# A change to a kernel

A Trainium2 kernel in raw Bass. Each change is traced through the code before it is run; then its result is given, and at the end why.

## The inputs

From the reference program:

~~~python
kernel_name = 'mk_seq_preln_d1_jaxref_r8_11cc29'
~~~

The reference program's inputs, by name, type and shape:

~~~text
L0_attn_x: float32 [4, 256, 512]
L0_attn_in_proj_w: float32 [18560, 512]
L0_attn_conv_w: float32 [10240, 1, 4]
L0_attn_conv_b: float32 [10240]
L0_attn_dt_bias: float32 [128]
L0_attn_A_log: float32 [128]
L0_attn_D: float32 [128]
L0_attn_norm_w: float32 [8192]
L0_attn_out_proj_w: float32 [512, 8192]
L0_ffn_w1: float32 [1792, 512]
L0_ffn_w1_scale: float32 [14, 4]
L0_ffn_w3: float32 [1792, 512]
L0_ffn_w3_scale: float32 [14, 4]
L0_ffn_w2: float32 [512, 1792]
L0_ffn_w2_scale: float32 [4, 14]
~~~

## The kernel

This version passes the check below. Parts that the changes do not touch are left out, as marked.

~~~python
from contextlib import ExitStack
import concourse.bass as bass
from concourse import mybir
F32 = mybir.dt.float32
F32R = mybir.dt.float32r
BF16 = mybir.dt.bfloat16
ALU = mybir.AluOpType
ACT = mybir.ActivationFunctionType
AX = mybir.AxisListType.X
P = 128
B, S, HID = 4, 256, 512
H, HD, N, G, K = 128, 64, 128, 8, 4
INTER = H * HD
TOK = B * S
HALF = TOK // 2
TT = TOK // P
KD = HID // P
TILES = INTER // P
TPG = TILES // G
PAR = K + 3
FF = 1792
FC = 256
# ... lines 23 to 28 left out
class Tally:
    def __init__(self, sem, start, step, window=0):
        self.sem, self.start, self.step, self.win = sem, start, step, window
    def at(self, g, j, n):
        return g * (TPG * self.step + self.win) + j * self.step + (self.start + n)
    def window(self, g, n):
        return g * (TPG * self.step + self.win) + (TPG * self.step + self.start + n)
def over_tiles(eng, step, window):
    with eng.Fori(0, G - 1) as g:
        with eng.Fori(0, TPG // 2 - 1) as p:
            step(g, 2 * p, 0, True, True, True)
            step(g, 2 * p + 1, 1, True, True, True)
        step(g, TPG - 2, 0, True, True, True)
        step(g, TPG - 1, 1, True, True, False)
        window(g, True)
    with eng.Fori(0, TPG // 2 - 1) as p:
        step(G - 1, 2 * p, 0, True, True, True)
        step(G - 1, 2 * p + 1, 1, True, True, True)
    step(G - 1, TPG - 2, 0, True, False, True)
    step(G - 1, TPG - 1, 1, False, False, False)
    window(G - 1, False)
BLOCKS = [(t, kk) for t in range(TT) for kk in range(2)]
LAST_BLOCKS = [(0, 0), (1, 0), (2, 0), (0, 1), (1, 1), (2, 1)] + BLOCKS[6:]
# ... lines 52 to 58 left out
def mamba_ffn(nc, x, win, wdt, par, parbc, dt_bias, a_log, wout, w1, w3, w2, s1, s3, s2, out):
    rows = nc.dram_tensor("rows", (H, 2, PARTS, B, P), BF16, kind="Internal").ap()
    faded = nc.dram_tensor("faded", (H, HALF), F32, kind="Internal").ap()
    with ExitStack() as ctx:
# ... lines 63 to 66 left out
        xhi = sb("xhi", [P, KD, TOK], F32R)
        xlo = sb("xlo", [P, KD, TOK], F32R)
        gated = sb("gated", [P, TPG, TOK])
        resid = sb("resid", [P, TT, HID])
# ... lines 71 to 76 left out
        g_hi = sb("g_hi", [P, 2, 4, P], F32R)
        g_lo = sb("g_lo", [P, 2, 4, P], F32R)
        v = sb("v", [P, 2, HALF])
        hs = sb("hs", [P, 2, TOK])
        gate = sb("gate", [P, 2, TOK])
# ... lines 82 to 90 left out
        sq = sb("sq", [P, HALF])
        after, bias_bc, nega_bc = [sq[:, i * P:(i + 1) * P] for i in range(3)]
        sqacc = sb("sqacc", [P, TOK])
# ... lines 94 to 103 left out
        rg = sb("rg", [P, TT])
# ... lines 105 to 116 left out
        fh = flat[:, 3 * TOK:4 * TOK].rearrange("p (a f) -> p a f", a=4)
        s1_sb, s3_sb, s2_sb = [xdt[:, i, 0:NFC * 8].rearrange("p (c n k) -> p c n k", c=NFC, n=2) for i in range(3)]
        up_hi = [w_hi[:, :, :, :].rearrange("p a b f -> p (a b) f"), wo_hi[:, 0:4, :]]
        up_lo = [w_lo[:, :, :, :].rearrange("p a b f -> p (a b) f"), wo_lo[:, 0:4, :]]
# ... lines 121 to 130 left out
        proj = [bank("proj0"), bank("proj1")]
        decay = [ctx.enter_context(nc.psum_tensor(f"decay{z}", [P, 2 * HALF], F32)) for z in range(2)]
        diff = [decay[0][:, 0:HALF], decay[0][:, HALF:2 * HALF]]
        ypair = ctx.enter_context(nc.psum_tensor("y", [P, 2 * HALF], F32))
        ybank = [ypair[:, 0:HALF], ypair[:, HALF:2 * HALF]]
# ... lines 136 to 146 left out
        n1 = {k: sem(f"norm1_{k}") for k in ("var", "rstd", "x", "turned", "upper", "lower")}
        n2 = {k: sem(f"norm2_{k}") for k in ("var", "rstd", "x", "turned", "upper", "lower")}
# ... lines 149 to 180 left out
        taken = Tally(sem("proj_taken"), 8, 4, 4)
        tap = Tally(sem("tap_done"), 6, 2, 4)
        convs = Tally(sem("conv_inner"), 12, 4, 8)
        tanh = Tally(sem("tanh_done"), 8, 4, 4)
# ... lines 185 to 193 left out
        ysum = Tally(sem("y_summed"), 2, 2)
        gdone = Tally(sem("gated_done"), 2, 2)
        sqs = Tally(sem("squares_done"), 0, 2)
        sacc = Tally(sem("squares_added"), 2, 2)
# ... lines 198 to 204 left out
        zeroed = Tally(sem("squares_zeroed"), 1, 0, 1)
        ghi = Tally(sem("g_upper"), 1, 0, 16)
        glo = Tally(sem("g_lower"), 2, 0, 16)
# ... lines 208 to 214 left out
        f_lod = sem("ffn_w_lower")
        f_gu = sem("ffn_gu_ready")
        f_th = sem("ffn_tanh")
        f_h = sem("ffn_h_quantised")
        f_chain = sem("ffn_vector_chain")
        f_tr = sem("ffn_h_transposed")
        f_hth = sem("ffn_hT_upper")
        f_htl = sem("ffn_hT_lower")
        f_y = sem("ffn_y_ready")
        f_acc = sem("ffn_y_added")
        block = ctx.enter_context(nc.Block())
        def halves(t, h):
# ... lines 227 to 232 stand in the diff
        def _(sp):
            for t in range(0, TT, 2):
                sp.dma_start(resid[:, t, :], x[t * P:(t + 1) * P, :]).then_inc(s_x[t], 16)
            sp.dma_start(wdt_raw, wdt).then_inc(s_wdt, 16)
            sp.dma_start(bias_bc, dt_bias.partition_broadcast(P)).then_inc(s_par, 16)
            def load_pair(n, before):
# ... lines 239 to 244 left out
            def load_rows(t, par_):
                for z in range(2):
                    for head in range(2):
                        first = 32 * (2 * z + head)
                        src = rows[bass.ds(2 * t + head, 1), z, :, :, :]
                        sp.dma_start(row_r[first:first + PARTS, par_, :], src.rearrange("a k b l -> (a k) (b l)"))\
                            .then_inc(s_rowq[par_], 16)
                        sp.dma_start(row_l[first + PARTS:first + PARTS + PARTS * B, par_, :],
                                     src.rearrange("a k b l -> (a k b) l")).then_inc(s_rowq[par_], 16)
            def load_fade(t):
                for head in range(2):
                    sp.dma_start(fade_l[:, head, :], faded[bass.ds(2 * t + head, 1), :]
# ... lines 257 to 274 left out
            def step(g, j, par_, nxt, nxt2, ahead):
# ... lines 276 to 284 left out
            def window(g, nxt):
                if nxt:
                    load_pair(9 * g + 11, split.window(g, 0))
# ... lines 288 to 290 left out
            def load_ffn(c, first):
                for w, src in enumerate((w1, w3, w2)):
                    if not first:
                        sp.wait_ge(f_hid, 3 * c + w - 2)
                        sp.wait_ge(f_lod, 3 * c + w - 2)
# ... lines 296 to 303 left out
            for t in range(TT):
                sp.wait_ge(f_acc, TT * (NFC - 1) + t + 3)
                sp.dma_start(out[t * P:(t + 1) * P, :], resid[:, t, :]).then_inc(s_out, 16)
            sp.wait_ge(s_out, 16 * TT)
        @block.gpsimd
        def _(pool):
            e = nc.gpsimd
            pool.sem_inc(gdone.sem, 2)
            pool.sem_inc(sacc.sem, 2)
            pool.sem_inc(glo.sem, 2)
# ... lines 314 to 342 left out
            e.memset(sqacc[:, :], 0.0).then_inc(zeroed.sem, 1)
            pool.wait_ge(s_wdt_split, 1)
            e.tensor_tensor(wo_lo[:, 0, :], wdt_raw, wo_hi[:, 0, :].bitcast(F32), ALU.subtract)\
                .then_inc(s_wdt_split, 1)
            def split_piece(slot, i, parts):
                pool.wait_ge(upper.sem, parts + (i + 1))
                e.tensor_tensor(w_lo[:, slot, i, :], w_raw[:, i, :],
                                w_hi[:, slot, i, :].bitcast(F32), ALU.subtract).then_inc(split.sem, 1)
# ... lines 351 to 356 left out
            e.tensor_tensor(rem, acum, parts[:, 0, :], ALU.subtract).then_inc(s_rest[0], 1)
            pool.wait_ge(s_rest[0], 1)
            pool.wait_ge(s_part[1], 1)
            e.tensor_tensor(parts[:, 2, :], rem, parts[:, 1, :], ALU.subtract).then_inc(s_part[2], 1)
            split_pair(1, 4)
            def weigh_past(g, j):
                pool.wait_ge(s_fade, (32 * TPG) * g + 32 * j + 32)
                pool.wait_ge(cbd.sem, cbd.at(g, 0, 0))
                pool.wait_ge(yready.sem, yready.at(g, j, 0))
                e.tensor_tensor(M[:, 4:6, :], fade_l[:, :, :], cb[:, 1:2, :].broadcast_to([P, 2, HALF]), ALU.mult)\
                    .then_inc(pdone.sem, 1)
            weigh_past(0, 0)
            def lower(g, i, nxt):
                t, kk = (BLOCKS if nxt else LAST_BLOCKS)[i]
                pool.wait_ge(ghi.sem, ghi.window(g, i + 1))
                if i == 0 and not nxt:
                    pool.wait_ge(gdone.sem, gdone.at(g, 4, 0))
                if i == (0 if nxt else 3):
                    pool.wait_ge(gdone.sem, gdone.window(g, 0))
                pool.wait_ge(gused.sem, gused.window(g, i - 1))
                e.tensor_tensor(g_lo[:, i % 2, :, :], gated[:, 4 * kk:4 * kk + 4, t * P:(t + 1) * P],
                                g_hi[:, i % 2, :, :].bitcast(F32), ALU.subtract).then_inc(glo.sem, 1)
            def step(g, j, par_, nxt, nxt2, ahead):
                if nxt2:
                    split_pair(par_, split.at(g, j, 0))
                pool.wait_ge(wohi.sem, wohi.at(g, j, 1))
                e.tensor_tensor(wo_lo[:, bass.ds(j, 1), :].rearrange("p a f -> p (a f)"), wo_raw[:, :],
                                wo_hi[:, bass.ds(j, 1), :].rearrange("p a f -> p (a f)").bitcast(F32),
# ... lines 385 to 416 stand in the diff
                    if i == (3 if nxt else 4):
                        pool.wait_ge(rdone.sem, rdone.window(g, 1))
                        e.tensor_tensor(rg[:, :], rg[:, :], minus_half[:, :], ALU.pow).then_inc(rroot.sem, 1)
                    if i in (8, 10) and nxt:
                        split_piece(1, i // 10, split.window(g, 0))
                    if not nxt:
                        if i == 5 or (i > 5 and i % 2 == 0):
                            done = i // 2 - 2
                            roots(n2, TT + done + 1, done + 1, done, 1)
                        if i == 5:
                            pool.wait_ge(s_ffs, 48)
                        if i in (5, 9):
                            dequantise(0, i // 8)
                        if i in (7, 11):
                            ffn_lower(0, 0, i // 8)
                if nxt:
                    weigh_past(g + 1, 0)
                if not nxt:
                    for t in range(TT - 2, TT):
                        roots(n2, TT + t + 1, t + 1, t, 1)
            def dequantise(c, w):
                sc = (s1_sb, s3_sb, s2_sb)[w]
                pool.wait_ge(f_ld[w], 16 * c + 16)
                if w < 2:
                    raw = f_raw[w].rearrange("p k (n f) -> p n k f", n=2)
                    scale = sc[:, bass.ds(c, 1), :, :].rearrange("p a n k -> p (a n) k")
                else:
                    raw = f_raw[w].rearrange("p k (n f) -> p k n f", n=4)
                    scale = sc[:, bass.ds(c, 1), :, :].rearrange("p a k n -> p (a k) n")
                shape = list(raw.shape)
                e.tensor_tensor(raw, raw, scale.unsqueeze(3).broadcast_to(shape), ALU.mult).then_inc(f_deq, 1)
            def ffn_lower(c, par_, w):
                pool.wait_ge(f_hid, 3 * c + w + 1)
                e.tensor_tensor(f_split(up_lo, down_lo, par_, w), f_raw[w],
                                f_split(up_hi, down_hi, par_, w).bitcast(F32), ALU.subtract).then_inc(f_lod, 1)
# ... lines 452 to 460 left out
        def _(act):
            e = nc.scalar
            act.sem_inc(ghi.sem, 1)
            for t in range(1, TT, 2):
                act.dma_start(resid[:, t, :], x[t * P:(t + 1) * P, :]).then_inc(s_x[t], 16)
# ... lines 466 to 468 left out
            def x_upper(n, t):
                act.wait_ge(n["turned"], t + 1)
                e.copy(xhi[:, :, t * P:(t + 1) * P],
                       turned_to(n, t)[:, :].rearrange("p (k f) -> p k f", k=KD)).then_inc(n["upper"], 1)
# ... lines 473 to 486 left out
            for h in range(2):
                act.wait_ge(s_dtp, h + 1)
                e.copy(halves(dt_heads, h), ybank[h][:, :]).then_inc(s_dtc, 1)
# ... lines 490 to 501 left out
            def hs_tanh(dst, h, ntaken):
                act.wait_ge(taken.sem, ntaken)
                e.activation(halves(dst, h), v[:, h, :], ACT.Tanh).then_inc(tanh.sem, 1)
            def gate_tanh(dst, h, nready, banks=proj):
                act.wait_ge(ready.sem, nready)
                e.activation(halves(dst, h), banks[h][:, :], ACT.Tanh, scale=0.5).then_inc(tanh.sem, 1)
# ... lines 508 to 510 left out
            e.activation(dtq, dte, ACT.Tanh, scale=0.5).then_inc(s_th, 1)
            act.wait_ge(s_th, 1)
            e.activation(dte, dte, ACT.Exp, scale=-1.0).then_inc(s_exp, 1)
# ... lines 514 to 519 left out
            for h in range(2):
                e.copy(halves(acum, h), ybank[h][:, :]).then_inc(s_cumread, 1)
# ... lines 522 to 555 left out
            def bounded(g, j, z):
                act.wait_ge(dready.sem, dready.at(g, j, z + 1))
                e.activation(decay[z][:, :], decay[z][:, :], ACT.Relu, scale=-1.0).then_inc(dbound.sem, 1)
            def exponential(g, j, z):
                act.wait_ge(dbound.sem, dbound.at(g, j, z + 1))
                e.activation(decay[z][:, :], decay[z][:, :], ACT.Exp, scale=-1.0).then_inc(edone.sem, 1)
# ... lines 562 to 567 left out
            def g_upper(g, i, nxt):
                t, kk = (BLOCKS if nxt else LAST_BLOCKS)[i]
                if i == 0 and not nxt:
                    act.wait_ge(gdone.sem, gdone.at(g, 4, 0))
                if i == (0 if nxt else 3):
                    act.wait_ge(gdone.sem, gdone.window(g, 0))
                act.wait_ge(gused.sem, gused.window(g, i - 1))
                act.wait_ge(glo.sem, glo.window(g, i - 1))
                e.copy(g_hi[:, i % 2, :, :], gated[:, 4 * kk:4 * kk + 4, t * P:(t + 1) * P]).then_inc(ghi.sem, 1)
            def step(g, j, par_, nxt, nxt2, ahead):
# ... lines 578 to 580 left out
                if nxt2:
# ... lines 582 to 585 left out
                e.activation(wo_raw[:, :], wo_raw[:, :], ACT.Copy,
                             scale=par_sb[:, bass.ds(TPG * g + j, 1), K + 2:K + 3].rearrange("p a b -> p (a b)"))\
# ... lines 588 to 591 left out
                e.copy(wo_hi[:, bass.ds(j, 1), :].rearrange("p a f -> p (a f)"), wo_raw[:, :])\
                    .then_inc(wohi.sem, 1)
                if not nxt2:
                    for i in range(2) if nxt else (2,):
                        g_upper(g, i, False)
                if nxt:
                    act.wait_ge(gdone.sem, gdone.at(g, j, 0))
                    hs_tanh(hs[:, 1 - par_, :], 0, taken.at(g, j, 1))
                if ahead:
                    bounded(g, j + 1, 0)
                if nxt:
                    hs_tanh(hs[:, 1 - par_, :], 1, taken.at(g, j, 2))
                if ahead:
                    bounded(g, j + 1, 1)
                if nxt:
                    gate_tanh(gate[:, 1 - par_, :], 0, ready.at(g, j, 3))
                if ahead:
                    exponential(g, j + 1, 0)
# ... lines 610 to 623 stand in the diff
                    bc_tile(g + 1, 0, ready.window(g, 0), taken.window(g, 0), silu.window(g, 0))
                if nxt:
                    g_upper(g, 0, nxt)
                    g_upper(g, 1, nxt)
                    bc_tile(g + 1, 1, ready.window(g, 0), taken.window(g, 0), silu.window(g, 0),
                            lambda: g_upper(g, 2, nxt))
                for i in range(3 if nxt else 4, 16):
                    g_upper(g, i, nxt)
                    if i == 7 and nxt:
                        upper_pair(1, 9 * g + 11)
                    if not nxt:
                        if i in (6, 10):
# ... lines 636 to 656 stand in the diff
                    act.wait_ge(f_tr, TT * c + t + 3)
                    act.wait_ge(f_y, TT * c + t + 1)
                    e.copy(ht_hi[:, t % 2, :, :], diff[t % 2][:, 0:FC].rearrange("p (a f) -> p a f", a=2))\
                        .then_inc(f_hth, 1)
                for t in range(TT):
                    if t < TT - 1:
                        tanh_half(c, t + 1)
                    elif nxt:
                        tanh_half(c + 1, 0)
# ... lines 666 to 669 left out
                    if first and t in (1, 2):
                        x_upper(n2, TT - 3 + t)
# ... lines 672 to 674 left out
        def _(pe):
            e = nc.tensor
            def three(o, hi_l, lo_l, hi_r, lo_r, first, last):
                e.matmul(o, hi_l, hi_r, start=first, stop=False)
                e.matmul(o, hi_l, lo_r, start=False, stop=False)
                return e.matmul(o, lo_l, hi_r, start=False, stop=last)
# ... lines 681 to 684 left out
            def turn_x(n, t, src):
                pe.wait_ge(n["x"], t + 1)
                ring = 2 if n is n2 else 4
                if t >= ring:
                    pe.wait_ge(n["lower"], t - ring + 1)
                for k in range(KD):
                    mm = e.transpose(turned_to(n, t)[:, k * P:(k + 1) * P], src[:, k * P:(k + 1) * P], ident[:, :])
                mm.then_inc(n["turned"], 1)
# ... lines 693 to 696 left out
            for h in range(2):
                pe.wait_ge(n1["lower"], TT // 2 * (h + 1))
                for k in range(KD):
                    mm = three(ybank[h][:, :], wo_hi[:, 0, k * P:(k + 1) * P], wo_lo[:, 0, k * P:(k + 1) * P],
                               xhi[:, k, h * HALF:(h + 1) * HALF], xlo[:, k, h * HALF:(h + 1) * HALF],
                               k == 0, k == KD - 1)
                mm.then_inc(s_dtp, 1)
            def project(slot, piece, h, nsplit, nfree, banks=proj):
                pe.wait_ge(split.sem, nsplit)
                if nfree is not None:
                    pe.wait_ge(taken.sem, nfree)
                for k in range(KD):
                    mm = three(banks[h][:, :], w_hi[:, slot, piece, k * P:(k + 1) * P],
# ... lines 710 to 712 left out
                mm.then_inc(ready.sem, 1)
# ... lines 714 to 718 left out
            for h in range(2):
                pe.wait_ge(s_dtc, h + 1)
                for c in range(TT // 2):
                    first = h * HALF + c * P
                    mm = e.transpose(dt_turned[h][:, c * P:(c + 1) * P], dt_heads[:, first:first + P], ident[:, :])
                mm.then_inc(s_dtt, 1)
# ... lines 725 to 727 left out
            for c in range(TT):
                mm = e.matmul(ybank[c // 4][:, (c % 4) * P:(c % 4 + 1) * P], dta[:, c * P:(c + 1) * P],
                              upto[:, :], start=True, stop=True)
            mm.then_inc(s_cum, 1)
            for b in range(B):
                mm = e.matmul(misc[:, b * P:(b + 1) * P], after, dta[:, 2 * b * P:(2 * b + 1) * P],
                              start=True, stop=True)
            mm.then_inc(s_cum, 1)
            def cbs(nsilu, first_own, past):
                pe.wait_ge(silu.sem, nsilu)
                for b in range(B):
                    first, second = 2 * b * P, (2 * b + 1) * P
                    cols = slice(b * P, (b + 1) * P)
                    e.matmul(first_own[:, cols], bc[:, 0, first:first + P], bc[:, 1, first:first + P], start=True, stop=True)
                    e.matmul(past[:, cols], bc[:, 0, first:first + P], bc[:, 1, second:second + P], start=True, stop=True)
                    mm = e.matmul(misc[:, cols], bc[:, 0, second:second + P], bc[:, 1, second:second + P], start=True, stop=True)
                mm.then_inc(cbr.sem, 1)
# ... lines 745 to 749 left out
            pe.wait_ge(taken.sem, 4)
            pe.wait_ge(s_fade_s, 1)
            cbs(4, *proj)
            first_unit(7)
            pe.wait_ge(taken.sem, 6)
            def exponents(g, j, par_):
# ... lines 756 to 758 left out
                for z in range(2):
                    for head in range(2):
                        first = 32 * (2 * z + head)
                        mm = e.matmul(decay[z][:, head * HALF:(head + 1) * HALF],
                                      row_l[first:first + PARTS + PARTS * B, par_, :],
                                      row_r[first:first + PARTS + PARTS * B, par_, :], start=True, stop=True)
                    mm.then_inc(dready.sem, 1)
            pe.wait_ge(s_marks, 48)
            pe.wait_ge(s_const, 12)
            exponents(0, 0, 0)
# ... lines 769 to 785 stand in the diff
                    kt = 4 * kk + k
                    e.matmul(o, g_hi[:, i % 2, k, :], wo_hi[:, kt, :], start=first, stop=False)
                    e.matmul(o, g_hi[:, i % 2, k, :], wo_lo[:, kt, :], start=False, stop=False)
                    mm = e.matmul(o, g_lo[:, i % 2, k, :], wo_hi[:, kt, :], start=False, stop=last)
                mm.then_inc(gused.sem, 1)
            def step(g, j, par_, nxt, nxt2, ahead):
                t = hs[:, par_, :]
                def turn():
                    pe.wait_ge(silu.sem, silu.at(g, j, 0))
                    pe.wait_ge(ysum.sem, ysum.at(g, j, 0))
                    pe.wait_ge(oadded.sem, oadded.at(g, 0, 0))
                    for c in range(TT):
                        mm = e.transpose(ypair[:, c * P:(c + 1) * P], t[:, c * P:(c + 1) * P], ident[:, :])
                    mm.then_inc(turned.sem, 1)
                def unit(n):
                    project(1 - par_, n // 2, n % 2, split.at(g, j, n // 2 - 1), taken.at(g, j, n - 1))
                def y():
# ... lines 803 to 805 left out
                    for b in range(B):
                        cols = slice(b * P, (b + 1) * P)
                        for z, part, slot, inputs in ((0, 0, 0, xdt[:, 2 * b, :]), (1, 0, 4, xfade[:, b, :]),
                                                      (1, 1, 2, xdt[:, 2 * b + 1, :])):
                            for head in range(2):
                                mm = e.matmul(
                                    ybank[b // 2][head * HD:(head + 1) * HD,
# ... lines 813 to 815 left out
                        if b % 2:
                            mm.then_inc(yready.sem, 1)
# ... lines 818 to 821 left out
                    unit(1)
                else:
                    out_block(g, 0, False)
                y()
                if ahead:
                    exponents(g, j + 1, 1 - par_)
# ... lines 828 to 833 stand in the diff
                        if n == 2:
                            pe.wait_ge(mdone.sem, mdone.window(g, 0))
                        project(1, n // 2, n % 2, split.window(g, n // 2 - 1), taken.window(g, min(n - 1, 0)),
                                bc_banks[1][n // 2])
                def variances():
                    pe.wait_ge(s_const, 13)
                    pe.wait_ge(sacc.sem, sacc.window(g, 0))
                    for t in range(TT):
                        mm = e.matmul(misc[:, t:t + 1], sqacc[:, t * P:(t + 1) * P], ones[:, :],
                                      start=True, stop=True)
                    mm.then_inc(varr.sem, 1)
                if nxt:
                    variances()
# ... lines 847 to 873 stand in the diff
                pe.wait_ge(f_acc, TT * c + t + 1)
                for k in range(2):
                    mm = three(ybank[t % 2][:, :], ht_hi[:, t % 2, k, :], ht_lo[:, t % 2, k, :],
                               down_hi[par_][:, k, :], down_lo[par_][:, k, :],
                               k == 0, k == 1)
                mm.then_inc(f_y, 1)
            def chunk(c, par_, nxt, first):
                for t in range(TT):
                    if t < TT - 1:
                        gate_up(c, par_, t + 1, first)
                    elif nxt:
                        gate_up(c + 1, 1 - par_, 0, False)
                    if t:
                        down(c, par_, t - 1)
                    elif not first:
                        down(c - 1, 1 - par_, TT - 1)
                    if first and t in (1, 2):
                        pe.wait_ge(f_htl, t + 2)
                        turn_x(n2, TT - 3 + t, hs[:, (TT - 3 + t) % 2, 0:HID])
                    pe.wait_ge(f_h, TT * c + t + 3)
                    pe.wait_ge(f_htl, TT * c + t + 1)
                    if first and t < 4:
                        pe.wait_ge(n2["lower"], t + 5)
                    for k in range(2):
                        mm = e.transpose(diff[t % 2][:, k * P:(k + 1) * P], fh[:, 2 + t % 2, k * P:(k + 1) * P], ident[:, :])
                    mm.then_inc(f_tr, 1)
# ... lines 900 to 903 left out
        def _(dve):
# ... lines 905 to 910 left out
            dve.sem_inc(ysum.sem, 2)
            dve.sem_inc(oadded.sem, 2)
            dve.sem_inc(f_h, 2)
# ... lines 914 to 921 left out
            def x_lower(n, t):
                dve.wait_ge(n["upper"], t + 1)
                cols = slice(t * P, (t + 1) * P)
                e.tensor_tensor(xlo[:, :, cols], turned_to(n, t)[:, :].rearrange("p (k f) -> p k f", k=KD),
                                xhi[:, :, cols].bitcast(F32), ALU.subtract).then_inc(n["lower"], 1)
# ... lines 927 to 940 left out
            e.tensor_scalar(par_sb[:, :, 0:K + 1], par_sb[:, :, 0:K + 1], 0.5, None, ALU.mult).then_inc(s_halved, 1)
            e.tensor_scalar(parbc_sb[:, :, :, :], parbc_sb[:, :, :, :], 0.5, None, ALU.mult).then_inc(s_halved, 1)
            def conv_rest(h, weights, ntap, nconv, between=None, banks=proj):
                dve.wait_ge(tap.sem, ntap)
                dst, src = per_batch(v[:, h, :]), per_batch(banks[h][:, :])
                for d in range(1, K):
                    if d > 1:
                        dve.wait_ge(convs.sem, nconv + (d - 1))
                    e.scalar_tensor_tensor(dst[:, :, d:S], src[:, :, 0:S - d], weights(K - 1 - d),
                                           dst[:, :, d:S], ALU.mult, ALU.add)\
                        .then_inc(taken.sem if d == K - 1 else convs.sem, 1)
# ... lines 952 to 957 left out
            def hs_silu(dst, h, ntanh):
                dve.wait_ge(tanh.sem, ntanh)
                e.scalar_tensor_tensor(halves(dst, h), halves(dst, h), 1.0, v[:, h, :], ALU.add, ALU.mult)\
                    .then_inc(silu.sem, 1)
            def gate_silu(dst, h, ntanh, banks=proj):
                dve.wait_ge(tanh.sem, ntanh)
                e.scalar_tensor_tensor(halves(dst, h), halves(dst, h), 1.0, banks[h][:, :], ALU.add, ALU.mult)\
                    .then_inc(taken.sem, 1)
# ... lines 966 to 972 left out
            for h in range(2):
                dve.wait_ge(s_dtt, h + 1)
                e.tensor_tensor(halves(dtv, h).rearrange("p (t f) -> p t f", t=4),
                                dt_turned[h][:, :].rearrange("p (t f) -> p t f", t=4),
                                bias_bc.unsqueeze(1).broadcast_to([P, 4, H]), ALU.add).then_inc(s_dtv, 1)
            dve.wait_ge(s_exp, 1)
            e.tensor_scalar(dtu, dte, 1.0, None, ALU.add).then_inc(s_u, 1)
# ... lines 980 to 1015 left out
            for h in range(2):
                hs_silu(hs[:, 0, :], h, h + 5)
            gate_silu(gate[:, 0, :], 0, 7, ybank)
            gate_silu(gate[:, 0, :], 1, 8, ybank)
            dve.wait_ge(s_fade_s, 1)
            e.tensor_tensor(fade_s[:, :, :], fade_s[:, :, :],
                            dt[:, :, :].rearrange("p (b z) h -> p z b h", z=2)[:, 0, :, :], ALU.mult)\
                .then_inc(s_fade_dt, 1)
            def weigh_own(g, j, z):
                dve.wait_ge(edone.sem, edone.at(g, j, z + 1))
                dve.wait_ge(yready.sem, yready.at(g, j, 0))
                e.tensor_tensor(M[:, 2 * z:2 * z + 2, :], decay[z][:, :].rearrange("p (a f) -> p a f", a=2),
                                cb[:, 2 * z:2 * z + 1, :].broadcast_to([P, 2, HALF]), ALU.mult)\
# ... lines 1029 to 1032 left out
            def step(g, j, par_, nxt, nxt2, ahead):
                t = TPG * g + j
                y = hs[:, par_, :]
                def times_dt():
# ... lines 1037 to 1039 left out
                    scale = dt[:, :, bass.ds(2 * t, 2)].unsqueeze(3).broadcast_to([P, TT, 2, HD])
                    e.tensor_tensor(xdt[:, :, :].rearrange("p c (a f) -> p c a f", a=2), src, scale, ALU.mult)\
                        .then_inc(xdts.sem, 1)
                    src = ypair[:, :].rearrange("p (b z a f) -> p z b a f", b=B, z=2, a=2)[:, 0, :, :, :]
                    scale = fade_s[:, :, bass.ds(2 * t, 2)].unsqueeze(3).broadcast_to([P, B, 2, HD])
                    e.tensor_tensor(xfade[:, :, :].rearrange("p b (a f) -> p b a f", a=2), src, scale, ALU.mult)\
# ... lines 1046 to 1051 stand in the diff
                              lambda: hs_silu(hs[:, 1 - par_, :], 0, tanh.at(g, j, 1)))
# ... lines 1053 to 1067 stand in the diff
                    for i in range(2):
                        bc_tile(g + 1, i, tap.window(g, 0), convs.window(g, 0), tanh.window(g, 0),
                                bc_banks[1][i])
# ... lines 1071 to 1083 stand in the diff
                    if not nxt:
                        dve.wait_ge(oadded.sem, oadded.window(g, t + 1))
                        moments(t)
                        if t == 0:
                            dve.wait_ge(gdone.sem, gdone.window(g, 0))
                        else:
# ... lines 1090 to 1095 stand in the diff
                if not nxt:
                    x_lower(n2, TT - 3)
            def second_norm(t):
                dve.wait_ge(n2["rstd"], t + 1)
                link(normalise(nbank[t % 2][:, :], t))
                reciprocals(t, nbank[t % 2][:, :], nbank[(t + 1) % 2][:, 0:KD], KD, link)
                if t >= 2:
                    dve.wait_ge(n2["turned"], t - 1)
                requantise(hs[:, t % 2, 0:HID], nbank[t % 2][:, :], t, KD).then_inc(n2["x"], 1)
            def reciprocals(t, src, peak, blocks, link):
                q = qs[:, t % 2, 0:blocks]
                link(e.tensor_reduce(peak, src.rearrange("p (n f) -> p n f", n=blocks), AX, ALU.max,
                                     apply_absolute_value=True))
                link(e.tensor_scalar(q, peak, 1.0 / FP8_MAX, 1e-12, ALU.mult, ALU.add))
                link(e.reciprocal(qr[:, t % 2, 0:blocks], q))
            def requantise(dst, src, t, blocks):
                for n in range(blocks):
                    cols = slice(n * QB, (n + 1) * QB)
# ... lines 1114 to 1120 stand in the diff
                made = [0]
                def chain(ins):
                    made[0] += 1
                    ins.then_inc(f_chain, 1)
                    dve.wait_ge(f_chain, CHAIN * n + made[0])
                dve.wait_ge(f_th, n + 1)
                g2, h = fh[:, t % 2, :], proj[t % 2][:, FC:2 * FC]
                chain(e.scalar_tensor_tensor(g2, g2, 1.0, proj[t % 2][:, 0:FC], ALU.add, ALU.mult))
                chain(e.scalar_tensor_tensor(h, g2, 0.5, h, ALU.mult, ALU.mult))
                reciprocals(t, h, proj[t % 2][:, 0:2], 2, chain)
# ... lines 1131 to 1137 stand in the diff
                e.tensor_tensor(resid[:, t, :], resid[:, t, :], ybank[t % 2][:, :], ALU.add).then_inc(f_acc, 1)
            def chunk(c, par_, nxt, first):
                def h_lower(t):
                    dve.wait_ge(f_hth, TT * c + t + 1)
                    e.tensor_tensor(ht_lo[:, t % 2, :, :], diff[t % 2][:, 0:FC].rearrange("p (a f) -> p a f", a=2),
                                    ht_hi[:, t % 2, :, :].bitcast(F32), ALU.subtract).then_inc(f_htl, 1)
                for t in range(TT):
                    if t < TT - 1:
                        hidden(c, t + 1)
                    elif nxt:
                        hidden(c + 1, 0)
                    if first and t in (1, 2):
                        x_lower(n2, TT - 3 + t)
                    h_lower(t)
                    if first and t == 0:
# ... lines 1153 to 1155 left out
                    elif not first:
# ... lines 1157 to 1160 left out
def kernel(**inputs):
# ... lines 1162 to 1166 left out
    x = a["attn_x"].reshape(TOK, HID)
    w = a["attn_in_proj_w"].reshape(-1, P, KD, P).transpose(0, 3, 2, 1).reshape(-1, P, HID)
    gate, hs, bm, cm = w[:TILES], w[TILES:2 * TILES], w[2 * TILES:2 * TILES + G], w[2 * TILES + G:2 * TILES + 2 * G]
# ... lines 1170 to 1183 left out
    ordered = {
        "x": x, "win": _np.stack(order), "wdt": w[-1], "par": par, "parbc": parbc,
        "dt_bias": a["attn_dt_bias"], "a_log": a["attn_A_log"],
        "wout": a["attn_out_proj_w"].T.reshape(TILES, P, HID),
        "w1": up[0], "w3": up[1], "w2": down,
        "s1": a["ffn_w1_scale"].reshape(NFC, FC // QB, KD), "s3": a["ffn_w3_scale"].reshape(NFC, FC // QB, KD),
# ... lines 1190 to 1201 left out
~~~

## The check

Each version is built for the chip and then run in the instruction-level simulator with its race detector on. The run must end, and the outputs must be finite and agree with the reference within bounds. A version can fail by a data race, a semaphore race, a deadlock, NaN or inf, wrong values, a read of memory that it has not written, or a refusal by the build. The simulator fills memory that was never written with NaN and refuses most reads of bytes that still belong to an earlier tile.

## Change 1, to the kernel above

~~~diff
--- before.py
+++ after.py
@@ -227,6 +227,8 @@
             return t[:, h * HALF:(h + 1) * HALF]
         def turned_to(n, t):
             return diff[t % 2] if n is n2 else xbank[t % 4]
+        def out_bank(t, nxt):
+            return ybank[t % 2] if nxt or t > 2 else (proj[0], proj[1], diff[1])[t]
         def per_batch(ap):
             return ap.rearrange("p (b s) -> p b s", b=2)
         @block.sync
@@ -385,32 +387,35 @@
                                 ALU.subtract).then_inc(wolo.sem, 1)
                 if not nxt2:
                     lower(g, 0 if nxt else 2, False)
-                pool.wait_ge(ghi.sem, ghi.at(g, 0, 0))
-                pool.wait_ge(glo.sem, glo.at(g, 0, 0))
-                for h in range(2):
-                    pool.wait_ge(ysum.sem, ysum.at(g, j, h + 1))
-                    pool.wait_ge(taken.sem, taken.at(g, j, 0))
-                    e.tensor_tensor(gated[:, bass.ds(j, 1), h * HALF:(h + 1) * HALF],
-                                    hs[:, par_:par_ + 1, h * HALF:(h + 1) * HALF],
-                                    gate[:, par_:par_ + 1, h * HALF:(h + 1) * HALF], ALU.mult)\
-                        .then_inc(gdone.sem, 1)
+                if nxt:
+                    pool.wait_ge(ghi.sem, ghi.at(g, 0, 0))
+                    pool.wait_ge(glo.sem, glo.at(g, 0, 0))
+                    for h in range(2):
+                        pool.wait_ge(ysum.sem, ysum.at(g, j, h + 1))
+                        pool.wait_ge(taken.sem, taken.at(g, j, 0))
+                        e.tensor_tensor(gated[:, bass.ds(j, 1), h * HALF:(h + 1) * HALF],
+                                        hs[:, par_:par_ + 1, h * HALF:(h + 1) * HALF],
+                                        gate[:, par_:par_ + 1, h * HALF:(h + 1) * HALF], ALU.mult)\
+                            .then_inc(gdone.sem, 1)
                 if ahead:
                     weigh_past(g, j + 1)
                 if nxt and not nxt2:
                     lower(g, 1, False)
                 pool.wait_ge(zeroed.sem, zeroed.at(g, 0, 0))
                 for h in range(2):
-                    if nxt:
+                    square = sq[:, :]
+                    if nxt2:
                         pool.wait_ge(gdone.sem, gdone.at(g, j, h + 1))
                         pool.wait_ge(sacc.sem, sacc.at(g, j, h))
                         pool.sem_inc(s_held_p)
                         one = gated[:, bass.ds(j, 1), h * HALF:(h + 1) * HALF].rearrange("p a f -> p (a f)")
-                        e.tensor_tensor(sq[:, :], one, one, ALU.mult).then_inc(sqs.sem, 1)
+                        e.tensor_tensor(square, one, one, ALU.mult).then_inc(sqs.sem, 1)
+                    else:
+                        square = halves(gate[:, par_, :], h)
+                        pool.wait_ge(sacc.sem, sacc.at(g, j, h))
                     pool.wait_ge(sqs.sem, sqs.at(g, j, h + 1))
-                    e.tensor_tensor(halves(sqacc, h), halves(sqacc, h), sq[:, :], ALU.add)\
+                    e.tensor_tensor(halves(sqacc, h), halves(sqacc, h), square, ALU.add)\
                         .then_inc(sacc.sem, 1)
-                    if not nxt and h == 0:
-                        lower(g, 3, False)
             def window(g, nxt):
                 for i in range(0 if nxt else 4, 16):
                     lower(g, i, nxt)
@@ -610,14 +615,13 @@
                     exponential(g, j + 1, 1)
                 if nxt:
                     gate_tanh(gate[:, 1 - par_, :], 1, ready.at(g, j, 4))
-                if not nxt:
+                if not nxt2:
                     for h in range(2):
                         act.wait_ge(gdone.sem, gdone.at(g, j, h + 1))
-                        act.wait_ge(sacc.sem, sacc.at(g, j, h))
-                        e.activation(sq[:, :], gated[:, bass.ds(j, 1), h * HALF:(h + 1) * HALF]
+                        e.activation(halves(gate[:, par_, :], h), gated[:, bass.ds(j, 1), h * HALF:(h + 1) * HALF]
                                      .rearrange("p a f -> p (a f)"), ACT.Square).then_inc(sqs.sem, 1)
-                        if h == 0:
-                            g_upper(g, 3, False)
+                if not nxt:
+                    g_upper(g, 3, False)
             def window(g, nxt):
                 if nxt:
                     act.wait_ge(yready.sem, yready.window(g, 0))
@@ -636,21 +640,22 @@
                             weights_upper(0, 0, i // 8)
                         if i >= 7 and i % 2:
                             x_upper(n2, (i - 7) // 2)
+                        if i == 15:
+                            tanh_half(0, 0)
                 if nxt:
                     decays(g + 1, 0)
                 if not nxt:
                     x_upper(n2, TT - 3)
+            def tanh_half(c, t):
+                act.wait_ge(f_gu, TT * c + t + 1)
+                act.wait_ge(f_h, TT * c + t + 1)
+                e.activation(fh[:, t % 2, :], proj[t % 2][:, 0:FC], ACT.Tanh, scale=0.5).then_inc(f_th, 1)
             def weights_upper(c, par_, w):
                 act.wait_ge(f_deq, 3 * c + w + 1)
                 e.copy(f_split(up_hi, down_hi, par_, w), f_raw[w]).then_inc(f_hid, 1)
             over_tiles(act, step, window)
             act.wait_ge(gused.sem, gused.window(G - 1, 2 * TT))
             act.wait_ge(glo.sem, glo.window(G - 1, 16))
-            def tanh_half(c, t):
-                act.wait_ge(f_gu, TT * c + t + 1)
-                act.wait_ge(f_h, TT * c + t + 1)
-                e.activation(fh[:, t % 2, :], proj[t % 2][:, 0:FC], ACT.Tanh, scale=0.5).then_inc(f_th, 1)
-            tanh_half(0, 0)
             weights_upper(0, 0, 2)
             def chunk(c, par_, nxt, first):
                 def h_upper(t):
@@ -769,17 +774,17 @@
             pe.wait_ge(taken.sem, 8)
             def out_block(g, i, nxt):
                 t, kk = (BLOCKS if nxt else LAST_BLOCKS)[i]
-                o = (proj if t < 2 and not nxt else ybank)[t % 2][:, :]
+                o = out_bank(t, nxt)[:, :]
                 if i == (0 if nxt else 3):
                     pe.wait_ge(wolo.sem, wolo.window(g, 0))
                 elif i == 0:
                     pe.wait_ge(wolo.sem, wolo.at(g, 4, 0))
-                if i == (0 if nxt else 2):
-                    pe.wait_ge(ysum.sem, ysum.window(g, 0))
+                if i == (0 if nxt else 6):
+                    pe.wait_ge((ysum if nxt else gdone).sem, (ysum if nxt else gdone).window(g, 0))
                 if i < 2 and not nxt:
                     pe.wait_ge(taken.sem, taken.at(g, TPG - 1, i - 1))
                 pe.wait_ge(glo.sem, glo.window(g, i + 1))
-                if kk == 0 and t >= (2 if nxt else 4):
+                if kk == 0 and t >= (2 if nxt else 5):
                     pe.wait_ge(oadded.sem, oadded.window(g, t - 1))
                 for k in range(4):
                     first, last = kk == 0 and k == 0, kk == 1 and k == 3
@@ -828,6 +833,16 @@
                 if nxt:
                     unit(2)
                     unit(3)
+            def gate_up(c, par_, t, first):
+                pe.wait_ge(f_lod, 3 * c + 2)
+                pe.wait_ge(f_h, TT * c + t + 1)
+                if first:
+                    pe.wait_ge(n2["lower"], t + 1)
+                for k in range(KD):
+                    mm = three(proj[t % 2][:, :],
+                               xhi[:, k, t * P:(t + 1) * P], xlo[:, k, t * P:(t + 1) * P],
+                               up_hi[par_][:, k, :], up_lo[par_][:, k, :], k == 0, k == KD - 1)
+                mm.then_inc(f_gu, 1)
             def window(g, nxt):
                 if nxt:
                     for n in range(4):
@@ -847,27 +862,19 @@
                 for i in range(0 if nxt else 1, 16):
                     t, kk = (BLOCKS if nxt else LAST_BLOCKS)[i]
                     out_block(g, i, nxt)
-                    if i == 3 and not nxt:
+                    if i == 2 and not nxt:
                         variances()
+                    if i == 14 and not nxt:
+                        gate_up(0, 0, 0, True)
                     if i == 9 and nxt:
                         pe.wait_ge(rdone.sem, rdone.window(g, 1))
                         cbs(silu.window(g, 4), *diff)
-                    if not nxt and kk and t >= 2:
-                        turn_x(n2, t - 2, hs[:, t % 2, 0:HID])
+                    if not nxt and (i == 6 or i > 6 and kk):
+                        done = 0 if i == 6 else t - 2
+                        turn_x(n2, done, hs[:, done % 2, 0:HID])
                     if i == 13 and nxt:
                         exponents(g + 1, 0, 0)
             over_tiles(pe, step, window)
-            def gate_up(c, par_, t, first):
-                pe.wait_ge(f_lod, 3 * c + 2)
-                pe.wait_ge(f_h, TT * c + t + 1)
-                if first:
-                    pe.wait_ge(n2["lower"], t + 1)
-                for k in range(KD):
-                    mm = three(proj[t % 2][:, :],
-                               xhi[:, k, t * P:(t + 1) * P], xlo[:, k, t * P:(t + 1) * P],
-                               up_hi[par_][:, k, :], up_lo[par_][:, k, :], k == 0, k == KD - 1)
-                mm.then_inc(f_gu, 1)
-            gate_up(0, 0, 0, True)
             def down(c, par_, t):
                 pe.wait_ge(f_lod, 3 * c + 3)
                 pe.wait_ge(f_htl, TT * c + t + 3)
@@ -1046,6 +1053,10 @@
                         .then_inc(xdts.sem, 1)
                 w = tile_weights(t + 1)
                 times_dt()
+                if not nxt:
+                    gate_silu(gate[:, par_, :], 1, tanh.at(g, j, 0))
+                    dve.wait_ge(ghi.sem, ghi.at(g, 0, 0))
+                    dve.wait_ge(glo.sem, glo.at(g, 0, 0))
                 if nxt:
                     conv_rest(0, w, tap.at(g, j, 1), convs.at(g, j, 0))
                     conv_rest(1, w, tap.at(g, j, 2), convs.at(g, j, 2),
@@ -1053,15 +1064,29 @@
                 own = tile_weights(t)
                 for h in range(2):
                     dve.wait_ge(yready.sem, yready.at(g, j, h + 1))
-                    e.scalar_tensor_tensor(halves(y, h), halves(y, h), own(K + 1), ybank[h][:, :],
-                                           ALU.mult, ALU.add).then_inc(ysum.sem, 1)
+                    e.scalar_tensor_tensor(halves(y, h) if nxt else ybank[h][:, :], halves(y, h), own(K + 1),
+                                           ybank[h][:, :], ALU.mult, ALU.add).then_inc(ysum.sem, 1)
+                    if not nxt:
+                        dve.wait_ge(ysum.sem, ysum.at(g, j, h + 1))
+                        dve.wait_ge(taken.sem, taken.at(g, j, 0))
+                        e.tensor_tensor(gated[:, bass.ds(j, 1), h * HALF:(h + 1) * HALF],
+                                        ybank[h][:, :].unsqueeze(1),
+                                        gate[:, par_:par_ + 1, h * HALF:(h + 1) * HALF], ALU.mult)\
+                            .then_inc(gdone.sem, 1)
+                if not nxt:
+                    dve.wait_ge(ghi.sem, ghi.window(g, 4))
+                    dve.wait_ge(glo.sem, glo.window(g, 3))
+                    dve.wait_ge(gdone.sem, gdone.window(g, 0))
+                    t3, kk3 = LAST_BLOCKS[3]
+                    e.tensor_tensor(g_lo[:, 1, :, :], gated[:, 4 * kk3:4 * kk3 + 4, t3 * P:(t3 + 1) * P],
+                                    g_hi[:, 1, :, :].bitcast(F32), ALU.subtract).then_inc(glo.sem, 1)
                 if nxt:
                     hs_silu(hs[:, 1 - par_, :], 1, tanh.at(g, j, 2))
                     gate_silu(gate[:, 1 - par_, :], 0, tanh.at(g, j, 3))
                 if ahead:
                     weigh_own(g, j + 1, 0)
                     weigh_own(g, j + 1, 1)
-                if nxt:
+                if nxt2:
                     gate_silu(gate[:, 1 - par_, :], 1, tanh.at(g, j, 4))
             def window(g, nxt):
                 if nxt:
@@ -1071,13 +1096,15 @@
                 dve.wait_ge(varr.sem, varr.window(g, 1))
                 e.tensor_scalar(rg[:, :], misc[:, 0:TT], 1.0 / (TPG * P), 4.0 * EPS, ALU.mult, ALU.add)\
                     .then_inc(rdone.sem, 1)
-                e.memset(sqacc[:, :], 0.0).then_inc(zeroed.sem, 1)
+                if nxt:
+                    e.memset(sqacc[:, :], 0.0).then_inc(zeroed.sem, 1)
                 dve.wait_ge(rroot.sem, rroot.window(g, 1))
                 for t in range(TT):
                     done = (BLOCKS if nxt else LAST_BLOCKS).index((t, 1)) + 1
                     dve.wait_ge(gused.sem, gused.window(g, done))
                     dve.wait_ge(oadded.sem, oadded.window(g, t - 1))
-                    e.scalar_tensor_tensor(resid[:, t, :], (proj if t < 2 and not nxt else ybank)[t % 2][:, :], rg[:, t:t + 1], resid[:, t, :],
+                    e.scalar_tensor_tensor(resid[:, t, :], out_bank(t, nxt)[:, :], rg[:, t:t + 1],
+                                           resid[:, t, :],
                                            ALU.mult, ALU.add).then_inc(oadded.sem, 1)
                     if t == 3 and nxt:
                         cbs_kept(cbr.window(g, 1), diff)
@@ -1090,6 +1117,8 @@
                             second_norm(t - 1)
                         if t >= 3:
                             x_lower(n2, t - 3)
+                        if t == TT - 2:
+                            hidden(0, 0)
                 if nxt:
                     weigh_own(g + 1, 0, 0)
                     weigh_own(g + 1, 0, 1)
@@ -1114,7 +1143,6 @@
                     ins = e.tensor_scalar(dst[:, cols], src[:, cols], qr[:, t % 2, n:n + 1], qs[:, t % 2, n:n + 1],
                                           ALU.mult, ALU.mult)
                 return ins
-            over_tiles(dve, step, window)
             CHAIN = 5
             def hidden(c, t):
                 n = TT * c + t
@@ -1131,7 +1159,7 @@
                 dve.wait_ge(f_tr, n + 1)
                 requantise(fh[:, 2 + t % 2, :], h, t, 2).then_inc(f_h, 1)
                 assert made[0] == CHAIN
-            hidden(0, 0)
+            over_tiles(dve, step, window)
             def add_y(c, t):
                 dve.wait_ge(f_y, TT * c + t + 3)
                 dve.wait_ge(f_acc, TT * c + t + 2)
~~~

### Trace

1. Hunks in order.
 - `out_bank`: last-window banks for t=0,1,2 become proj[0], proj[1], diff[1].
 - Pool `step`: the gated product runs only with `nxt`. Pool squares only with `nxt2`; otherwise it adds `gate` halves. `lower(g, 3, False)` goes.
 - ACT `step`: squares for the last two tiles go into `gate`, and the `sacc` wait is dropped. `g_upper(g, 3, False)` follows the squares.
 - ACT window: `tanh_half(0, 0)` at i=15.
 - PE `out_block`: new banks, a `gdone` wait at i=6, the `oadded` wait from t>=5.
 - PE window: `gate_up(0,0,0,True)` at i=14, variances at i=2, the `turn_x` schedule changed.
 - DVE `step`: the last tile's `gate_silu`, y in `ybank`, gated product, and block 3 of `g_lo`.
 - DVE window: no last memset, new banks, `hidden(0, 0)` at t=6; `over_tiles` moved down.

2. Constants: TILES=64, TPG=8, TT=8, G=8. The last group calls step(7,6,0,True,False,True), then step(7,7,1,False,False,False), then window(7,False). LAST_BLOCKS is (0,0),(1,0),(2,0),(0,1),(1,1),(2,1),(3,0),(3,1) and so on to (7,1).

3. `taken`: does the moved `gate_silu` keep the count? Step 6 has nxt2 False, so its closing `gate_silu(gate[:, 1 - par_, :], 1, ...)` is skipped, and step 7 issues it with `tanh.at(g, 7, 0)`, which equals `tanh.at(g, 6, 4)`. The product then waits `taken.at(g, 7, 0)`, the same total. Closed.

4. `gdone` now has Pool (tiles to 6) and DVE (tile 7) as incrementers. DVE's product follows `yready.at(g,7,1)`, raised by PE's y(7). That matmul reads M[:, 4:6], written by `weigh_past(g,7)`, which Pool issues after its two tile-6 products. The wait inside y is left out. The Trainium skill's TensorE page gives GPSIMD as strict FIFO per Q7, and the tile-6 products precede there. No failure is shown.

5. `sqs`: Pool raises it to tile 5, ACT for tiles 6 and 7. ACT's tile-6 square waits `gdone.at(g,6,1)`, a Pool product issued after Pool waited `sqs.at(g,5,2)`. Closed by that wait. ACT writes `gate[:, par_]` only after `gdone.at(g,j,h+1)`, so the product has read it; Pool adds after `sqs.at(g,j,h+1)`. `s_held_p` loses two increments; no reader of it is printed.

6. Operands: DVE `scalar_tensor_tensor` takes `hs` in SBUF and one `ybank` input and writes fp32 PSUM. The product takes one PSUM input and one SBUF input. The PSUM page allows one tensor input from PSUM. Shapes are [P,1,512] on both sides. Legal.

7. Banks: block 2 writes diff[1], part of decay[0]. Its last reader is `weigh_own(7,7,0)`, whose M feeds y(7), ahead of block 2 on PE; y's own waits are partly left out. `turn_x(n2,1)` also writes diff[1], at i=7, but waits `n["x"]` 2. `second_norm(1)` runs at DVE t=2 after the residual add of t=2. Blocks on `ybank` start at i=6, where PE waits `gdone.window(g, 0)`, after DVE has read `ybank`. Closed.

8. Cycle check of the early FFN start. DVE at t=6 calls `hidden(0, 0)`, waiting `f_th` 1. ACT's `tanh_half` follows `g_upper(15)`, which needs `gused` 14 (block 13) and `glo` 14. `x_upper(n2, 4)` needs `turned` 5, raised at i=13 after `second_norm(4)`, which DVE issues at t=5. PE's `gate_up` after block 14 needs `oadded` for t=5 and `n2["lower"]` 1, both earlier on DVE. `f_lod` 2 comes from Pool at i=7 and 11. No cycle. proj[0] was read at t=0, before `n2["lower"]` 1.

9. `variances()` at i=2 waits `sacc.window(g,0)`: Pool's adds follow ACT squares, which follow DVE's gdone. None needs block 3. Closed.

10. `glo`: with `start` 2 and `sem_inc(glo.sem, 2)`, window(g,n) means n lower blocks finished. In the last window Pool raises blocks 0, 1, 2, 4 to 15, and DVE raises block 3. DVE waits `ghi.window(g, 4)` and `glo.window(g, 3)`, so block 3 follows Pool's block 2. Is Pool's block 4 ordered after DVE's block 3?

11. Pool's `lower(7, 4, False)` waits `ghi.window(g, 5)` and `gused.window(g, 3)`; the i==0 and i==3 waits do not apply. `gused.window(g, 3)` means PE has finished blocks 0, 1 and 2, as `gused.window(G - 1, 2 * TT)` for all sixteen shows. `ghi` 5 is ACT's `g_upper(4)`, which waits `gused.window(g, 3)` and `glo.window(g, 3)`: three lowers again.

12. Other routes: Pool's last adds depend on ACT squares and hence on DVE's `gdone`, which DVE raises before its `g_lo` instruction. PE raises `gused` for block 2 before `variances()` and block 3. The `rdone` wait stands after `lower(4)`. No chain contains the DVE increment of `glo`.

13. So once `glo` counts three, DVE (block 3) and Pool (block 4) can both raise it to four. PE's `out_block(7, 3, False)` waits `glo.window(g, 4)`, which either increment meets. Likewise ACT's `g_upper(5)` waits `glo.window(g, 4)`. If Pool is first, PE reads `g_lo[:, 1]` while DVE may not have written it. Before the change all sixteen increments came from Pool in program order.

14. The likely timing has DVE first: it needs only `g_upper(3)`, while Pool must also wait for `g_upper(4)`. Values would then be right in that run, yet the wait remains ambiguous, which a race detector over orderings would report. A data race on `g_lo` is secondary and needs the opposite timing.

15. Weighing: banks, counts of `taken`, `sqs` and the early `hidden` close on printed waits. The one unclosed place is `glo` with increments from two engines and no order between the fourth and fifth. The forecast is a semaphore race on `glo` in the last window; possible unseen readers of `s_held_p` and aliases of `fh` leave some residue.

Verdict before the run: it fails with a semaphore race (chance of passing: 21 in 100).

### Result

The version failed with a semaphore race.

~~~text
SemaphoreRace: Pool (I-1346) increments semaphore 189:g_lower from 118 to 119 and is not ordered after PE (I-4602)'s wait for it >= 118, which can be met by DVE (I-7052) (incremented it to 118) and also by this update: on hardware the wait may pass after either.
~~~

## Trying a fix

Step 13 found it. `glo.window(7, 4)` is 118: PE's wait for block 3, DVE I-7052 raising 117 to 118, and Pool I-1346 raising 118 to 119 for block 4. Pool's block 4 must follow DVE's increment, so Pool waits for 118 before it.

~~~diff
--- before.py
+++ after.py
@@ -418,4 +418,6 @@
                         .then_inc(sacc.sem, 1)
             def window(g, nxt):
+                if not nxt:
+                    pool.wait_ge(glo.sem, glo.window(g, 4))
                 for i in range(0 if nxt else 4, 16):
                     lower(g, i, nxt)
~~~

The new wait orders Pool's increments for blocks 4 to 15 after DVE's for block 3, which already follows block 2, so every `glo` count has one source. DVE needs only `ghi` 4, `glo` 3 and `gdone`, all reached before Pool's window, so no cycle arises. Any left-out readers of `s_held_p` and aliases of `fh` could still hide a second fault, but the printed waits favour a pass. Chance of passing: 77 in 100.

The patched version passed the check.

The run confirms that the semaphore race is gone and that the check meets no second fault; the patched version was not run on a chip. The patch cures the fault, at the cost of any overlap between Pool's block 4 and DVE's block 3. A wait for `glo.window(g, 4)` in ACT's `g_upper` for block 4 would order Pool too, through `ghi`.

The forecast's "all reached before Pool's window" is false: `g_upper(3)` waits for PE's block 1 and may finish later. What holds is that nothing DVE needs comes from Pool's window.

## Why change 1 failed

For a wait for at least a count, an increment that it did not count is safe when it is ordered after the wait, or after the increments that the wait counted. Pool's block 4 was ordered after neither. Before the change Pool alone raised `glo` after the starting `sem_inc`, in program order, so its block 4 always came after block 3.

By the code a chip could be harmed: with Pool first, PE may read `g_lo[:, 1]` before DVE wrote it (not run).

The trace in hindsight. Steps 10 to 13 decided it, and they hold.

Step 14 is false in "it needs only `g_upper(3)`": DVE also waits `glo.window(g, 3)` and `gdone.window(g, 0)`. Its guess that DVE comes first agrees with the message.

Steps 4 and 7 leaned partly on left-out waits in `y`, and step 5 left open whether anything reads `s_held_p`. The patched version passes with those lines unchanged, which settles them for the simulator only.

The `g_lo` data race of step 13 depends on Pool coming first; the patch's wait on `glo` removes that order too.

To carry over. When a change moves one increment of a counted semaphore to another engine, check each place where the increments pass from one engine to the other: it is safe when the later increment is ordered after the earlier one, or when, for each wait, every increment that it does not count is ordered after that wait or after the increments that it counts. Otherwise an increment that a wait does not count may satisfy it.
